# A change to a kernel

A Trainium2 kernel in Tile for eight cores. Each change is traced through the code before it is run; then its result is given, and at the end why.

## The reference

~~~python
import numpy as np
import jax
import jax.numpy as jnp
def _softmax(x, axis=-1):
    return jax.nn.softmax(x, axis=axis)
def _gelu(x):
    return jax.nn.gelu(x, approximate=True)
def _silu(x):
    return jax.nn.silu(x)
def _sigmoid(x):
    return jax.nn.sigmoid(x)
def _layernorm(x, axis=-1, eps=1e-05):
    m = jnp.mean(x, axis=axis, keepdims=True)
    v = jnp.var(x, axis=axis, keepdims=True)
    return (x - m) / jnp.sqrt(v + eps)
def _scatter_add(tgt, idx, src, axis=0):
    return tgt.at[idx].add(src)
def _segment_sum(src, seg, n):
    return jax.ops.segment_sum(src, seg, n)
kernel_name = 'mk_recurrent_d1_jaxref_r4_487fc5'
def setup_float32(seed: int=0):
    np.random.seed(seed)
    _w = jnp.asarray
    def _L0_attn_setup():
        import jax, jax.numpy as jnp
        import numpy as np
        HIDDEN = 512
        KEY = 512
        EPS = 1e-05
        key = jax.random.key(0)
        k1, k2, k3 = jax.random.split(key, 3)
        B, S = (4, 512)
        x = jax.random.normal(k1, (B, S, HIDDEN), dtype=jnp.float32)
        bq = 1.0 / np.sqrt(HIDDEN)
        qkv = jax.random.uniform(k2, (HIDDEN, KEY * 3), minval=-bq, maxval=bq, dtype=jnp.float32)
        bo = 1.0 / np.sqrt(KEY)
        o_proj = jax.random.uniform(k3, (KEY, HIDDEN), minval=-bo, maxval=bo, dtype=jnp.float32)
        gamma = jnp.ones((HIDDEN,), dtype=jnp.float32)
        beta = jnp.zeros((HIDDEN,), dtype=jnp.float32)
        return {'x': x, 'qkv': qkv, 'o_proj': o_proj, 'gamma': gamma, 'beta': beta}
    _L0_attn_in = _L0_attn_setup()
    def _L0_ffn_setup():
        import jax, jax.numpy as jnp
        import numpy as np
        E, TOP_K, D, H = (8, 2, 512, 352)
        B, S = (2, 512)
        key = jax.random.key(0)
        ks = jax.random.split(key, 8)
        x = jax.random.normal(ks[0], (B, S, D), dtype=jnp.float32)
        gate_w = jax.random.normal(ks[1], (E, D), dtype=jnp.float32) * (1.0 / np.sqrt(D))
        gate_b = jax.random.normal(ks[2], (E,), dtype=jnp.float32) * 0.01
        bias = jnp.zeros((E,), dtype=jnp.float32)
        w1 = jax.random.normal(ks[3], (E, H, D), dtype=jnp.float32) * (1.0 / np.sqrt(D))
        b1 = jax.random.normal(ks[4], (E, H), dtype=jnp.float32) * 0.01
        w2 = jax.random.normal(ks[5], (E, D, H), dtype=jnp.float32) * (1.0 / np.sqrt(H))
        b2 = jax.random.normal(ks[6], (E, D), dtype=jnp.float32) * 0.01
        return {'x': x, 'gate_w': gate_w, 'gate_b': gate_b, 'bias': bias, 'w1': w1, 'b1': b1, 'w2': w2, 'b2': b2}
    _L0_ffn_in = _L0_ffn_setup()
    _d = {'L0_attn_x': _L0_attn_in['x'], 'L0_attn_qkv': _L0_attn_in['qkv'], 'L0_attn_o_proj': _L0_attn_in['o_proj'], 'L0_attn_gamma': _L0_attn_in['gamma'], 'L0_attn_beta': _L0_attn_in['beta'], 'L0_ffn_gate_w': _L0_ffn_in['gate_w'], 'L0_ffn_gate_b': _L0_ffn_in['gate_b'], 'L0_ffn_bias': _L0_ffn_in['bias'], 'L0_ffn_w1': _L0_ffn_in['w1'], 'L0_ffn_b1': _L0_ffn_in['b1'], 'L0_ffn_w2': _L0_ffn_in['w2'], 'L0_ffn_b2': _L0_ffn_in['b2']}
    _x0 = _d['L0_attn_x']
    _d['L0_attn_x'] = jax.random.normal(jax.random.fold_in(jax.random.key(0), 1), (2, 2048, 512), dtype=_x0.dtype)
    del _x0
    return _d
def reference_float32(L0_attn_x, L0_attn_qkv, L0_attn_o_proj, L0_attn_gamma, L0_attn_beta, L0_ffn_gate_w, L0_ffn_gate_b, L0_ffn_bias, L0_ffn_w1, L0_ffn_b1, L0_ffn_w2, L0_ffn_b2):
    def _L0_attn_ref(x, qkv, o_proj, gamma, beta):
        import jax, jax.numpy as jnp
        import numpy as np
        HIDDEN = 512
        KEY = 512
        EPS = 1e-05
        residual = x
        mu = jnp.mean(x, axis=-1, keepdims=True)
        var = jnp.mean((x - mu) ** 2, axis=-1, keepdims=True)
        x_norm = (x - mu) / jnp.sqrt(var + EPS) * gamma + beta
        q = x_norm @ qkv[:, :KEY]
        k = x_norm @ qkv[:, KEY:2 * KEY]
        v = x_norm @ qkv[:, 2 * KEY:]
        scale = 1.0 / jnp.sqrt(jnp.float32(KEY))
        scores = jnp.einsum('bsk,btk->bst', q, k) * scale
        S_len = x.shape[1]
        causal = jnp.tril(jnp.ones((S_len, S_len), dtype=bool))
        scores = jnp.where(causal[None], scores, -jnp.inf)
        attn = jax.nn.softmax(scores, axis=-1)
        out = attn @ v
        out = out @ o_proj
        return out + residual
    def _L0_ffn_ref(x, gate_w, gate_b, bias, w1, b1, w2, b2):
        import jax, jax.numpy as jnp
        import numpy as np
        E, TOP_K, D, H = (8, 2, 512, 352)
        B, S = (2, 512)
        b, s, d = x.shape
        xf = x.reshape(-1, d)
        scores = xf @ gate_w.T + gate_b + bias
        top_scores, top_idx = jax.lax.top_k(scores, TOP_K)
        gates = jax.nn.softmax(top_scores, axis=-1)
        comb = jnp.sum(jax.nn.one_hot(top_idx, E, dtype=gates.dtype) * gates[..., None], axis=1)
        h = jax.nn.silu(jnp.einsum('td,ehd->teh', xf, w1) + b1)
        y = jnp.einsum('teh,edh->ted', h, w2) + b2
        out = jnp.einsum('ted,te->td', y, comb)
        return out.reshape(b, s, d)
    x = L0_attn_x
    xn = _layernorm(x, axis=-1)
    s = _L0_attn_ref(xn, L0_attn_qkv, L0_attn_o_proj, L0_attn_gamma, L0_attn_beta)
    g = _silu(_L0_ffn_ref(xn, L0_ffn_gate_w, L0_ffn_gate_b, L0_ffn_bias, L0_ffn_w1, L0_ffn_b1, L0_ffn_w2, L0_ffn_b2))
    x = x + s * g
    return x
def setup_inputs():
    return {k: jnp.asarray(v).astype(jnp.bfloat16) for k, v in setup_float32(0).items()}
def reference(**inputs):
    out = reference_float32(**{k: v.astype(jnp.float32) for k, v in inputs.items()})
    return jax.tree.map(lambda v: v.astype(jnp.bfloat16), out)
~~~

## The kernel

This version passes the check below. Parts that the changes do not touch are left out, as marked.

~~~python
import contextlib
import concourse.bass as bass
import concourse.tile as tile
from concourse import mybir
from concourse.libnrt import PhysicalAddress, get_dma_mask_from_physical, logical_to_physical_core_id
from concourse.masks import make_identity
BF = mybir.dt.bfloat16
F32 = mybir.dt.float32
I32 = mybir.dt.int32
U32 = mybir.dt.uint32
ALU = mybir.AluOpType
ACT = mybir.ActivationFunctionType
AX = mybir.AxisListType
EPS = 1e-5
AFTER = mybir.DependencyInfo(mybir.DependencyClass.Sync, mybir.DependencyReason.DATA)
CAP = 96
NH = CAP // 16
SROWS = 8 * CAP
def input_shard_spec():
    return {"L0_attn_x": ("core_a", None, None)}
def kernel(tc, ins, outs):
    nc = tc.nc
    x = ins["L0_attn_x"]
    qkv = ins["L0_attn_qkv"]
    w1_d, w2_d, b1_d, b2_d = (ins["L0_ffn_" + n] for n in ("w1", "w2", "b1", "b2"))
    out = outs[0]
    pid = nc.partition_id()
    c = pid % 4
    with contextlib.ExitStack() as es:
        P1 = es.enter_context(tc.sbuf_pool(name="one", bufs=1))
        W2 = es.enter_context(tc.sbuf_pool(name="work", bufs=2))
        W4 = es.enter_context(tc.sbuf_pool(name="work4", bufs=4))
        PT = es.enter_context(tc.psum_pool(name="ps_t", bufs=3))
        PM = es.enter_context(tc.psum_pool(name="ps_m", bufs=4))
        PV = es.enter_context(tc.psum_pool(name="ps_v", bufs=1))
        DR = es.enter_context(tc.tile_pool(name="dram", bufs=1, space=bass.MemoryType.DRAM))
        xr = [P1.tile([128, NH, 512], BF, name=f"xr{a}") for a in range(2)]
        every = P1.tile([128, 8, 2048], BF, name="every")
        wvo = P1.tile([128, 8, 5, 64], BF, name="wvo")
        ybuf = [DR.tile([SROWS + 256, 512], BF, name=f"ybuf{a}") for a in range(2)]
        stb = DR.tile([8, 32, 32], F32, name="stb")
        sbuf = [DR.tile([SROWS, 512], BF, name=f"sendbuf{a}") for a in range(2)]
        cc = es.enter_context(tc.collective(
            replica_groups=[list(range(8))], sems=12,
            shared_outs=[t[:] for t in xr] + [every[:], wvo[:], ybuf[0][:], ybuf[1][:], stb[:]]))
        xo = P1.tile([128, 4, 512], BF, name="xo")
        xk = P1.tile([128, 16, 512], BF, name="xk")
        xv = x[0].rearrange("(t p c) d -> c p t d", c=4, p=128)
        gwn = P1.tile([8, 512], BF, name="gwn")
        gb = P1.tile([128, 2, 8], BF, name="gb")
        gbet_b = P1.tile([128, 2, 4], BF, name="gbet_b")
        wqk = P1.tile([128, 4, 1024], BF, name="wqk", tag="wqk")
        wvv = P1.tile([128, 8, 512], BF, name="wvv")
        wv, wvT = wvv[:, 0:4, :], wvv[:, 4:8, :]
        wo = P1.tile([128, 4, 64], BF, name="wo")
        w1n = P1.tile([128, 3, 512], BF, name="w1n")
        w2n = P1.tile([128, 4, 352], BF, name="w2n")
        w2T = P1.tile([128, 3, 512], BF, name="w2T")
        b1b = P1.tile([128, 3], BF, name="b1b")
        def ldk(eng, t0, t1):
            eng.dma_start(out=xk[:, t0:t1, :], in_=x[0, 128 * t0:128 * t1, :].rearrange("(t p) d -> p t d", p=128))
        zt = P1.tile([128, 3, 512], BF, name="zt", tag="zt")
# ... lines 63 to 66 left out
        with tc.manual_schedule(engines={mybir.EngineType.SP}):
            for f in range(2):
                nc.sync.dma_start(out=xo[:, 2 * f:2 * f + 2, :],
                                  in_=xv[bass.ds(c, 1), :, 2 * f:2 * f + 2, :].rearrange("o p t d -> (o p) t d"))
            nc.sync.dma_start(out=gbet_b[:, 0, :], in_=ins["L0_attn_gamma"][:].rearrange("(k p) -> p k", p=128))
            nc.sync.dma_start(out=gbet_b[:, 1, :], in_=ins["L0_attn_beta"][:].rearrange("(k p) -> p k", p=128))
            nc.sync.dma_start(out=wqk[:, :, 512:1024], in_=qkv[:, 512:1024].rearrange("(k p) n -> p k n", p=128))
            nc.sync.dma_start(out=wqk[:, :, 0:512], in_=qkv[:, 0:512].rearrange("(k p) n -> p k n", p=128))
            ldk(nc.sync, 2, 4)
            nc.sync.dma_start(out=gb[:, 0, :], in_=ins["L0_ffn_gate_b"][:].unsqueeze(0).to_broadcast([128, 8]))
            nc.sync.dma_start(out=gb[:, 1, :], in_=ins["L0_ffn_bias"][:].unsqueeze(0).to_broadcast([128, 8]))
            ldk(nc.sync, 4, 8)
        ident = P1.tile([128, 128], BF, name="ident")
        make_identity(nc, ident[:])
        identf = P1.tile([128, 128], F32, name="identf")
        nc.gpsimd.tensor_copy(identf[:], ident[:])
        ones = P1.tile([128, 128], BF, name="ones")
        lstr = P1.tile([128, 128], BF, name="lstr")
# ... lines 85 to 87 left out
        io8 = P1.tile([128, 8], F32, name="io8")
        nc.gpsimd.iota(io8[:], pattern=[[1, 8]], base=0, channel_multiplier=0, allow_small_or_imprecise_dtypes=True)
        tokf = P1.tile([128, 4, 2], F32, name="tokf")
        nc.gpsimd.iota(tokf[:].rearrange("p (a t) j -> p a t j", t=2), pattern=[[0, 2], [128, 2], [0, 2]], base=SROWS, channel_multiplier=1, allow_small_or_imprecise_dtypes=True)
        big = P1.tile([128, 132], BF, name="big")
# ... lines 93 to 95 left out
        dmask = P1.tile([128, 32], BF, name="dmask")
        hT = P1.tile([128, 3, 512 * 3], BF, name="hT")
        nc.gpsimd.memset(hT[96:97, 2, :], 1.0)
        pT = P1.tile([128, 16, 512], BF, name="pT")
# ... lines 100 to 102 left out
        def tposes(srcs, n=128):
            tp = PT.tile([128, 1024], BF, name="tp")
            for i, s in enumerate(srcs):
                nc.tensor.transpose(tp[:s.shape[1], n * i:n * i + s.shape[0]], s, ident[:s.shape[0], :s.shape[0]])
            return tp[:, 0:512]
        def mvstats(src, t0, n, mv):
            for t in range(t0, t0 + n):
                st = W4.tile([128, 6], F32, name="bnst")
                nc.vector.bn_stats(st[:], src[:, t, :])
                nc.vector.bn_aggr(mv[:, t, :], st[:])
        xkT = P1.tile([128, 4, 2048], BF, name="xkT")
        def keytr(g, eng, ks=range(4), ts=range(4)):
            n = 128 * len(ts)
            c0 = 512 * g + 128 * ts[0]
            for k in ks:
                tp = tposes([xk[:, 4 * g + t, 128 * k:128 * k + 128] for t in ts])
                (eng.copy if eng is nc.scalar else eng.tensor_copy)(xkT[:, k, c0:c0 + n], tp[:, 0:n])
        def late_loads(sdi):
            ld = nc.sync.dma_start(out=wv, in_=qkv[:, 1024:1536].rearrange("(k p) n -> p k n", p=128))
            tc.add_manual_dep(ld.ins, sdi.ins.name, AFTER, reason="routing goes first")
            nc.sync.dma_start(out=wo[:], in_=ins["L0_attn_o_proj"].rearrange("(k p) (r n) -> r p k n", p=128, n=64)[bass.ds(pid, 1)]
                              .rearrange("o p k n -> (o p) k n"))
            e1 = bass.ds(pid, 1)
            nc.sync.dma_start(out=w1n[:, 0:2, :], in_=w1_d[e1, 0:256, :].rearrange("o (m p) d -> p (o m) d", p=128))
            nc.sync.dma_start(out=w1n[:96, 2, :], in_=w1_d[e1, 256:352, :].rearrange("o p d -> (o p) d"))
            nc.sync.dma_start(out=w2n[:], in_=w2_d[e1].rearrange("o (k p) h -> p (o k) h", p=128))
            nc.sync.dma_start(out=b1b[:, 0:2], in_=b1_d[e1, 0:256].rearrange("o (m p) -> p (o m)", p=128))
            nc.sync.dma_start(out=b1b[:96, 2:3], in_=b1_d[e1, 256:352].rearrange("o (m p) -> p (o m)", p=96))
            nc.sync.dma_start(out=w2T[96:97, 2, :], in_=b2_d[e1, :])
        ms = es.enter_context(contextlib.ExitStack())
        ms.enter_context(tc.manual_schedule(engines={mybir.EngineType.PE, mybir.EngineType.DVE, mybir.EngineType.Activation}))
        ACTE, DVEE = nc.scalar, nc.vector
        def busy(n):
            ps = PM.tile([128, 512], F32, name="mm")
            for _ in range(n):
                nc.tensor.matmul(ps[:], lhsT=zt[:, 0, 0:128], rhs=zt[:, 1, :], start=True, stop=True)
        busy(5)
        warm = P1.tile([128, 1], F32, name="warm")
# ... lines 141 to 143 left out
        keytr(0, ACTE, ts=(0, 1))
        busy(2)
        omv = P1.tile([128, 4, 2], F32, name="omv")
        mvstats(xo, 0, 4, omv)
        ors = P1.tile([128, 2, 4], F32, name="ors")
        DVEE.tensor_scalar(ors[:, 0, :], omv[:, :, 1], EPS, None, ALU.add)
        DVEE.tensor_scalar(ors[:, 1, :], omv[:, :, 1], 1.0 + EPS, EPS * EPS, ALU.mult, ALU.add)
        xoT = P1.tile([128, 4, 512], BF, name="xoT", tag="xoT")
# ... lines 152 to 157 left out
        gwT = P1.tile([128, 4, 8], BF, name="gwT")
        tpg = tposes([gwn[:, 128 * k:128 * k + 128] for k in range(4)], n=8)
        DVEE.tensor_copy(gwT[:].rearrange("p a b -> p (a b)"), tpg[:, :32])
        gbet = P1.tile([128, 2, 4], F32, name="gbet")
        DVEE.tensor_copy(gbet[:], gbet_b[:])
        gam, bet = gbet[:, 0, :], gbet[:, 1, :]
        DVEE.reciprocal(ors[:], ors[:])
        or1, or2 = ors[:, 0, :], ors[:, 1, :]
        ost = P1.tile([128, 2, 4], F32, name="ost")
        DVEE.tensor_copy(ost[:, 0, :], omv[:, :, 0])
        DVEE.tensor_copy(ost[:, 1, :], or2)
        zo = P1.tile([128, 4, 512], BF, name="zo", tag="zo")
        for t in range(4):
            DVEE.tensor_scalar(zo[:, t, :], xo[:, t, :], omv[:, t, 0:1], or2[:, t:t + 1], ALU.subtract, ALU.mult)
        gbs = P1.tile([128, 8], F32, name="gbs")
        busy(6)
        pst = PM.tile([128, 512], F32, name="mm")
# ... lines 175 to 177 left out
        smsg = P1.tile([32, 32], F32, name="smsg")
        smi = DVEE.tensor_copy(smsg[:], pst[:32, 0:32])
        sinc = cc.remote_dma_broadcast_einops(stb[:], smsg[:], remote_sem=cc.sems[11], repeat="R p f -> S R p f")
        cc.wait_inc(cc.sems[11], sinc, acquire=[stb[:]])
        kst = P1.tile([128, 4, 2, 4], F32, name="kst")
        with tc.manual_schedule(engines={mybir.EngineType.SP}):
            ld = nc.sync.dma_start(out=xk[:, 8:12, :], in_=x[0, 1024:1536, :].rearrange("(t p) d -> p t d", p=128))
            tc.add_manual_dep(ld.ins, smi.ins.name, AFTER, reason="the message goes first")
# ... lines 186 to 191 left out
        xn = P1.tile([128, 4, 512], BF, name="xn")
        def mkxn(t):
            DVEE.tensor_scalar(xn[:, t, :], xo[:, t, :], omv[:, t, 0:1], or1[:, t:t + 1], ALU.subtract, ALU.mult)
        def wkg(k):
            nc.gpsimd.tensor_tensor(wqk[:, k, 512:1024], wqk[:, k, 512:1024], gbet_b[:, 0, k:k + 1].to_broadcast([128, 512]), ALU.mult)
        S48 = [128, 4, 8]
        S428 = [128, 4, 2, 8]
        S42 = [128, 4, 2]
        t1 = P1.tile(S48, F32, name="t1")
        swn = P1.tile([128, 8], F32, name="swn")
        sc = P1.tile(S48, F32, name="sc")
        xqwk = P1.tile([128, 8, 512], BF, name="xqwk", tag="ya")
        xqT, wkT = xqwk[:, 0:4, :], xqwk[:, 4:8, :]
        for k in range(4):
            wkg(k)
# ... lines 207 to 214 left out
        wks = P1.tile([128, 4], F32, name="wks")
        qT = P1.tile([128, 4, 512], BF, name="qT", tag="xoT")
        def qmm(m):
            ps = PM.tile([128, 512], F32, name="mm")
            for k in range(4):
                nc.tensor.matmul(ps[:], lhsT=wqk[:, k, 128 * m:128 * m + 128], rhs=xqT[:, k, :], start=(k == 0), stop=(k == 3))
            (ACTE.copy if m % 2 == 0 else DVEE.tensor_copy)(qT[:, m, :], ps[:])
        def wktr(m):
            tp = tposes([wqk[:, t, 512 + 128 * m:512 + 128 * m + 128] for t in range(4)])
            ACTE.activation(wkT[:, m, :], tp[:], ACT.Identity, accum_out=wks[:, m:m + 1])
        qmm(0)
        pg = PM.tile([128, 512], F32, name="mm")
# ... lines 227 to 232 left out
        qmm(1)
        wktr(0)
        wktr(1)
        qmm(2)
        wktr(2)
# ... lines 238 to 243 left out
        qmm(3)
        wktr(3)
        top = P1.tile(S48, F32, name="top")
        idx = P1.tile(S48, U32, name="idx")
# ... lines 248 to 251 left out
        idf = P1.tile([128, 4, 2], F32, name="idf")
        DVEE.tensor_copy(idf[:], idx[:, :, 0:2])
        oh = P1.tile(S428, F32, name="oh")
        DVEE.tensor_tensor(oh[:], io8[:].unsqueeze(1).unsqueeze(1).to_broadcast(S428),
                           idf[:].unsqueeze(3).to_broadcast(S428), ALU.is_equal)
        msk = P1.tile(S48, BF, name="msk")
        DVEE.tensor_tensor(msk[:], oh[:, :, 0, :], oh[:, :, 1, :], ALU.add)
        DVEE.tensor_scalar(wks[:], wks[:], 1.0 / 512, None, ALU.mult)
        for k in range(4):
            DVEE.tensor_scalar(wkT[:, k, :], wkT[:, k, :], wks[:, k:k + 1], None, ALU.subtract)
        pp = PM.tile([128, 512], F32, name="mm")
# ... lines 263 to 266 left out
        tm = P1.tile(S428, F32, name="tm")
        DVEE.tensor_tensor(tm[:], oh[:], pp[:, 0:32].rearrange("p (a b) -> p a b", b=8).unsqueeze(2).to_broadcast(S428), ALU.mult)
        psel = P1.tile(S42, F32, name="psel")
        DVEE.reduce_sum(psel[:], tm[:], axis=AX.X)
        rs = P1.tile(S42, F32, name="rs")
        DVEE.scalar_tensor_tensor(rs[:], idf[:], float(CAP), psel[:], ALU.mult, ALU.add)
        ov_ = P1.tile(S42, F32, name="ov_")
        DVEE.tensor_scalar(ov_[:], psel[:], float(CAP), 4096.0, ALU.is_ge, ALU.mult)
        sidx = P1.tile(S42, I32, name="sidx")
        sdi = DVEE.tensor_tensor(sidx[:], rs[:], ov_[:], ALU.add)
        q2T = P1.tile([128, 4, 512], BF, name="q2T", tag="q2")
        def q2mm(m):
            ps = PM.tile([128, 512], F32, name="mm")
            for k in range(4):
                nc.tensor.matmul(ps[:], lhsT=wkT[:, k, 128 * m:128 * m + 128], rhs=qT[:, k, :], start=(k == 0), stop=(k == 3))
            ACTE.activation(q2T[:, m, :], ps[:], ACT.Copy, scale=float(512 ** -0.5))
        q2mm(0)
        keytr(0, DVEE, (0, 1), ts=(2, 3))
        q2mm(1)
        keytr(0, DVEE, (2, 3), ts=(2, 3))
        mkxn(0)
        mkxn(1)
        q2mm(2)
        keytr(1, ACTE, (0, 1))
        q2mm(3)
        keytr(1, DVEE, (2, 3))
# ... lines 293 to 308 left out
        bad = P1.tile([128, 4], F32, name="bad")
        gi = P1.tile(S42, F32, name="gi")
        gidx = P1.tile(S42, I32, name="gidx")
        ed = P1.tile([128, 4], F32, name="ed")
        nb = P1.tile([128, 4], F32, name="nb")
# ... lines 314 to 320 left out
        betb = P1.tile([128, 4, 128], BF, name="betb")
        DVEE.tensor_copy(betb[:], bet.unsqueeze(2).to_broadcast([128, 4, 128]))
        def score(kt):
            q0 = 32 * kt
            ps = PM.tile([128, 512], F32, name="mm")
            for k in range(4):
                nc.tensor.matmul(ps[:, q0:], lhsT=xkT[:, k, 128 * kt:128 * kt + 128], rhs=q2T[:, k, q0:],
                                 start=(k == 0), stop=(k == 3))
            ACTE.activation(pT[:, kt, q0:], ps[:, q0:], ACT.Exp, scale=kst[:, kt % 4, 1, kt // 4:kt // 4 + 1])
        def mask(kt):
            DVEE.tensor_tensor(pT[:, kt, 32 * kt:32 * kt + 32], pT[:, kt, 32 * kt:32 * kt + 32], dmask[:], ALU.mult)
        DVEE.tensor_copy(dmask[:], big[:, bass.ds(c, 128)].rearrange("p (j s) -> p j s", s=4)[:, :, 0])
        w1T = P1.tile([128, 4, 352], BF, name="w1T")
        def wvtr(k):
            tp = tposes([wv[:, t, 128 * k:128 * k + 128] for t in range(4)])
            DVEE.tensor_copy(wvT[:, k, :], tp[:])
        def w1tr(k):
            tp = tposes([w1n[:(128 if m < 2 else 96), m, 128 * k:128 * k + 128] for m in range(3)])
            DVEE.tensor_copy(w1T[:, k, :], tp[:, :352])
        gg = P1.tile([128, 2, 4], F32, name="gg")
        gw_ = P1.tile([128, 2, 4], F32, name="gw_")
# ... lines 342 to 349 left out
        psv = PV.tile([128, 512], F32, name="psv")
        for kt in range(16):
# ... lines 352 to 358 left out
            elif kt < 12:
                wvtr(kt - 8)
            else:
                w1tr(kt - 12)
                for k in range(4):
                    nc.tensor.matmul(psv[:, 64 * (kt - 12):64 * (kt - 12) + 64], lhsT=wvT[:, k, 128 * (kt - 12):128 * (kt - 12) + 128],
                                     rhs=wo[:, k, :], start=(k == 0), stop=(k == 3))
        mask(14)
        mask(15)
        wvs = P1.tile([128, 5, 64], BF, name="wvs")
        wvu = P1.tile([128, 4, 64], BF, name="wvu")
        ACTE.copy(wvu[:].rearrange("p k c -> p (k c)"), psv[:, 0:256])
        psum = P1.tile([128, 512], F32, name="psum")
        nc.gpsimd.tensor_copy(psum[:], pT[:, 0, :])
        for kt in range(1, 16):
            nc.gpsimd.tensor_tensor(psum[:, 32 * kt:], psum[:, 32 * kt:], pT[:, kt, 32 * kt:], ALU.add)
        ACTE.activation(warm[:], warm[:], ACT.Silu)
        rl = P1.tile([128, 4], F32, name="rl")
        lp = PV.tile([128, 512], F32, name="psv")
        psb = P1.tile([128, 512], BF, name="psb")
        nc.gpsimd.tensor_copy(psb[:], psum[:])
        def sums():
            for t in range(4):
                nc.tensor.matmul(lp[:, t:t + 1], lhsT=psb[:, 128 * t:128 * t + 128], rhs=ones[:, 0:1], start=True, stop=True)
        flag_i = P1.tile([1, 1], I32, name="flag_i")
        flb = P1.tile([128, 4], BF, name="flb")
        def flags():
            nc.vector.reciprocal(rl[:], lp[:, 0:4])
            fl = P1.tile([128, 4], F32, name="fl")
            nc.vector.tensor_scalar(fl[:], lp[:, 0:4], 1e-20, None, ALU.is_gt)
            nc.vector.scalar_tensor_tensor(fl[:], lp[:, 0:4], 1e30, fl[:], ALU.is_lt, ALU.mult)
            nc.vector.tensor_tensor(flb[:], bad[:], fl[:], ALU.subtract)
        def flag():
            fp = PM.tile([128, 512], F32, name="mm")
            nc.tensor.matmul(fp[:1, 0:4], lhsT=ones[:, 0:1], rhs=flb[:], start=True, stop=True)
            fi = P1.tile([1, 1], F32, name="fi")
            nc.vector.reduce_sum(fi[:], fp[:1, 0:4], axis=AX.X)
            nc.vector.tensor_scalar(flag_i[:], fi[:], 512.0, None, ALU.add)
        z = xk
        def norm(kts):
            for kt in kts:
                nc.vector.tensor_scalar(z[:, kt, :], xk[:, kt, :], kst[:, kt % 4, 0, kt // 4:kt // 4 + 1],
                                        kst[:, kt % 4, 1, kt // 4:kt // 4 + 1], ALU.subtract, ALU.mult)
        for a in range(2):
            cc.wait_inc(cc.sems[a], inc, acquire=[xr[a][:]])
        yv = [ybuf[a][0:SROWS, :].rearrange("(p h) d -> p h d", h=NH) for a in range(2)]
        res = P1.tile([128, 4, 512], BF, name="res", tag="zo")
        HC = 128 * NH
        xgTs = [None, None]
        def xtr(a, ks=range(4)):
            if xgTs[a] is None:
                xgTs[a] = W2.tile([128, 4, HC], BF, name="xgT")
            xgT = xgTs[a]
            for k in ks:
                tp = PT.tile([128, 1024], BF, name="tp")
                for h in range(NH):
                    nc.tensor.transpose(tp[:, 128 * h:128 * h + 128], xr[a][:, h, 128 * k:128 * k + 128], ident[:])
                (nc.scalar.copy if k == (3, 1)[a] else nc.vector.tensor_copy)(xgT[:, k, :], tp[:, 0:HC])
        def w2tr():
            for m in range(3):
                n = 128 if m < 2 else 96
                tp = tposes([w2n[:, k, 128 * m:128 * m + n] for k in range(4)])
                (nc.scalar.copy if m % 2 else nc.vector.tensor_copy)(w2T[:n, m, :], tp[:n, 0:512])
        def ffn1(a):
            xgT = xgTs[a]
            for m in range(3):
                n = 128 if m < 2 else 96
                for f in range(2):
                    fs = slice(HC // 2 * f, HC // 2 * f + HC // 2)
                    ps = PM.tile([128, 512], F32, name="mm")
                    for k in range(4):
                        nc.tensor.matmul(ps[:n, 0:HC // 2], lhsT=w1T[:, k, 128 * m:128 * m + n], rhs=xgT[:, k, fs],
                                         start=(k == 0), stop=(k == 3))
                    nc.scalar.activation(hT[:n, m, HC * a + fs.start:HC * a + fs.stop], ps[:n, 0:HC // 2], ACT.Silu, bias=b1[:n, m:m + 1])
        def ffn2(a, y, hs):
            for h in hs:
                ps = PM.tile([128, 512], F32, name="mm")
                for m in range(3):
                    n = 128 if m < 2 else 97
                    nc.tensor.matmul(ps[:], lhsT=hT[:n, m, HC * a + 128 * h:HC * a + 128 * h + 128], rhs=w2T[:n, m, :],
                                     start=(m == 0), stop=(m == 2))
                (nc.scalar.copy if h % 2 else nc.vector.tensor_copy)(y[:, h, :], ps[:])
        def ret(a, y, hs, sem):
            return cc.remote_dma_broadcast_einops(yv[a][:, hs, :], y[:, hs, :], remote_sem=sem, rearrange="R (S p) h d -> S (R p) h d")
        xtr(0)
        DVEE.tensor_tensor(wvs[:, 0:4, :], psv[:, 0:256].rearrange("p (k c) -> p k c", c=64),
                           gam.unsqueeze(2).to_broadcast([128, 4, 64]), ALU.mult)
        ps = PM.tile([128, 512], F32, name="mm")
        for k in range(4):
            nc.tensor.matmul(ps[:, 0:64], lhsT=betb[:, k, :], rhs=wvu[:, k, :], start=(k == 0), stop=(k == 3))
        nc.scalar.copy(wvs[:, 4, :], ps[:, 0:64])
# ... lines 450 to 452 left out
        b1 = P1.tile([128, 3], F32, name="b1")
# ... lines 454 to 456 left out
        norm(range(10))
        cc.wait_inc(cc.sems[10], vinc, acquire=[wvo[:]])
        yA = P1.tile([128, NH, 512], BF, name="yA", tag="ya")
        ffn2(0, yA, (0, 1))
# ... lines 461 to 471 left out
        for t in range(4):
            nc.vector.tensor_tensor(res[:, t, :].rearrange("p (r c) -> p r c", c=64),
                                    xn[:, t, :].rearrange("p (r c) -> p r c", c=64), wvo[:, :, 4, :], ALU.add)
        ms.close()
        flag = nc.values_load(flag_i[0:1, 0:1], min_val=0, max_val=1024)
        with tc.If(flag != 0, preferred_fallthrough_block=False):
# ... lines 478 to 481 left out
            sS = P1.tile([128, 2048], F32, name="sS", tag="wqk")
            pr = W2.tile([128, 2048], BF, name="pr", tag="xgT")
            mx = P1.tile([128, 2], F32, name="mx")
# ... lines 485 to 487 left out
            xnT = W2.tile([128, 4, 512], BF, name="xnT", tag="xgT")
            with tc.For_i(0, 4, 1, hint_engines=()) as t:
                for kb in range(4):
                    ps = PT.tile([128, 512], F32, name="tp")
# ... lines 492 to 506 left out
            comb = P1.tile([128, 4, 8], F32, name="comb")
            nc.vector.tensor_tensor(oh[:], oh[:], gg[:].rearrange("p j t -> p t j").unsqueeze(3).to_broadcast(S428), ALU.mult)
            nc.vector.tensor_tensor(comb[:], oh[:, :, 0, :], oh[:, :, 1, :], ALU.add)
            acc = P1.tile([128, 4, 512], F32, name="acc", tag="wqk")
            w1e = P1.tile([128, 3, 512], BF, name="w1e", tag="xoT")
            w2e = P1.tile([128, 4, 384], BF, name="w2e", tag="zt")
            w1m = W2.tile([128, 4, 128], BF, name="w1m", tag="oT")
            w2m = W2.tile([128, 512], BF, name="w2m", tag="oT")
            b2e = P1.tile([128, 512], BF, name="b2e")
            b1eb = P1.tile([128, 3], BF, name="b1eb")
            b1e = P1.tile([128, 3], F32, name="b1e")
            hm = P1.tile([128, 512], BF, name="hm")[:]
# ... lines 519 to 522 left out
            with tc.For_i(0, 8, 1, hint_engines=()) as e:
# ... lines 524 to 533 left out
                with tc.For_i(0, 3, 1, hint_engines=()) as m:
# ... lines 535 to 538 left out
                    ps = PT.tile([128, 512], F32, name="tp")
# ... lines 540 to 542 left out
                    for t in range(4):
                        ps = PT.tile([128, 512], F32, name="tp")
                        nc.tensor.matmul(ps[:], lhsT=hm[:, 128 * t:128 * t + 128], rhs=w2m[:], start=True, stop=True)
                        nc.vector.scalar_tensor_tensor(acc[:, t, :], ps[:], comb[:, t, ee], acc[:, t, :], ALU.mult, ALU.add)
            accb = W2.tile([128, 4, 512], BF, name="accb", tag="xgT")
# ... lines 548 to 550 left out
        mines = [P1.tile([128, 512], BF, name=f"mine{t}") for t in range(4)]
        ygs, gts, oTs = [], [None] * 4, [None] * 4
        def gather(t):
                a = t // 2
                yg = [W4.tile([128, 512], BF, name=f"yg{j}") for j in range(2)]
                for j in range(2):
                    nc.gpsimd.indirect_dma_start(
                        out=yg[j][:], out_offset=None, in_=ybuf[a][:, :],
                        in_offset=bass.IndirectOffsetOnAxis(ap=gidx[:, t, j:j + 1].bitcast(U32), axis=0))
                ygs.append(yg)
        def pv(t, ms=range(4)):
            if oTs[t] is None:
                oTs[t] = W2.tile([128, 512], BF, name="oT")
            ps = PT.tile([128, 512], F32, name="tp")
            for i, m in enumerate(ms):
                for kt in range(4 * t + 4):
                    q0 = max(0, 32 * (kt - 4 * t))
                    nc.tensor.matmul(ps[:, 128 * i + q0:128 * i + 128], lhsT=z[:, kt, 128 * m:128 * m + 128],
                                     rhs=pT[:, kt, 128 * t + q0:128 * t + 128], start=(kt == 0), stop=(kt == 4 * t + 3))
            nc.scalar.copy(oTs[t][:, 128 * ms[0]:128 * ms[-1] + 128], ps[:, 0:128 * len(ms)])
        def proj(t, nh=1):
            w = 512 // nh
            pss = [PM.tile([128, 512], F32, name="mm") for _ in range(nh)]
            for ks in ((0, 1), (2, 3)):
                for i, ps in enumerate(pss):
                    for k in ks:
                        nc.tensor.matmul(ps[:, 0:w].rearrange("p (r c) -> p r c", c=64), lhsT=oTs[t][:, 128 * k:128 * k + 128],
                                         rhs=wvo[:, 8 // nh * i:8 // nh * i + 8 // nh, k, :], start=(k == 0), stop=(k == 3))
# ... lines 579 to 586 left out
        def gate(t):
            yg = ygs[t]
            nc.vector.tensor_scalar(yg[0][:], yg[0][:], gw_[:, 0, t:t + 1], None, ALU.mult)
            nc.vector.scalar_tensor_tensor(yg[1][:], yg[1][:], gw_[:, 1, t:t + 1], yg[0][:], ALU.mult, ALU.add)
            gts[t] = W4.tile([128, 512], BF, name="gt")
        def act(t):
            nc.scalar.activation(gts[t][:], ygs[t][1][:], ACT.Silu)
        yB = P1.tile([128, NH, 512], BF, name="yB", tag="wqk")
        with tc.manual_schedule(engines={mybir.EngineType.PE, mybir.EngineType.DVE, mybir.EngineType.Activation, mybir.EngineType.Pool}):
            cc.wait_inc(cc.sems[2], rinc, acquire=[ybuf[0][:]])
            gather(0)
            gather(1)
# ... lines 599 to 609 left out
            rinc2 = ret(1, yB, slice(4, 6), cc.sems[4])
            cc.wait_inc(cc.sems[3], rinc, acquire=[ybuf[1][:]])
            cc.wait_inc(cc.sems[4], rinc2, acquire=[ybuf[1][:]])
            gather(2)
            gather(3)
# ... lines 615 to 629 left out
        for arm in tc.SwitchCoreId([mybir.EngineType.Pool, mybir.EngineType.SP], n=128):
# ... lines 631 to 640 left out
            else:
                cc.wait_entry_barrier(synchronizes=[every[:]])
                tot = sum(bin(get_dma_mask_from_physical(phys[r], phys[0])).count("1") for r in range(1, 8))
                for i, (t, f0, f1) in enumerate(pieces):
                    fs = slice(512 * t + f0, 512 * t + f1)
                    nc.sync.dma_start(out=ov[t, :, 0, 0, f0:f1], in_=mines[t][:, f0:f1])
                    cc.wait_inc(cc.sems[5 + i], tot, acquire=[every[:, :, fs]])
                    nc.sync.dma_start(out=ov[t, :, 0, 1:4, f0:f1], in_=every[:, 1:4, fs])
                    nc.sync.dma_start(out=ov[t, :, 1, :, f0:f1], in_=every[:, 4:8, fs])
~~~

## The check

Each version is built for the chip and then run in the instruction-level simulator with its race detector on. The run must end, and the outputs must be finite and agree with the reference within bounds. A version can fail by a data race, a semaphore race, a deadlock, NaN or inf, wrong values, a read of memory that it has not written, or a refusal by the build. The simulator fills memory that was never written with NaN and refuses most reads of bytes that still belong to an earlier tile. Tile gives a tile its slot at its first write; tiles of one tag take their slots in the order in which the code first writes them, while other ready work may be reordered; a deadlock over slots is found when the kernel is built.

## Change 1, to the kernel above

~~~diff
--- before.py
+++ after.py
@@ -26,6 +26,7 @@
     out = outs[0]
     pid = nc.partition_id()
     c = pid % 4
+    hb = pid // 4
     with contextlib.ExitStack() as es:
         P1 = es.enter_context(tc.sbuf_pool(name="one", bufs=1))
         W2 = es.enter_context(tc.sbuf_pool(name="work", bufs=2))
@@ -36,23 +37,31 @@
         DR = es.enter_context(tc.tile_pool(name="dram", bufs=1, space=bass.MemoryType.DRAM))
         xr = [P1.tile([128, NH, 512], BF, name=f"xr{a}") for a in range(2)]
         every = P1.tile([128, 8, 2048], BF, name="every")
-        wvo = P1.tile([128, 8, 5, 64], BF, name="wvo")
+        wvo = P1.tile([128, 8, 3, 128], BF, name="wvo")
+        wqk_ = P1.tile([128, 4096], BF, name="wqk", tag="wqk")
+        gq = wqk_[:, 0:2080].rearrange("p (r f) -> p r f", f=260)
         ybuf = [DR.tile([SROWS + 256, 512], BF, name=f"ybuf{a}") for a in range(2)]
         stb = DR.tile([8, 32, 32], F32, name="stb")
         sbuf = [DR.tile([SROWS, 512], BF, name=f"sendbuf{a}") for a in range(2)]
         cc = es.enter_context(tc.collective(
-            replica_groups=[list(range(8))], sems=12,
-            shared_outs=[t[:] for t in xr] + [every[:], wvo[:], ybuf[0][:], ybuf[1][:], stb[:]]))
+            replica_groups=[list(range(8))], sems=13,
+            shared_outs=[t[:] for t in xr] + [every[:], wvo[:], gq, ybuf[0][:], ybuf[1][:], stb[:]]))
         xo = P1.tile([128, 4, 512], BF, name="xo")
         xk = P1.tile([128, 16, 512], BF, name="xk")
         xv = x[0].rearrange("(t p c) d -> c p t d", c=4, p=128)
         gwn = P1.tile([8, 512], BF, name="gwn")
         gb = P1.tile([128, 2, 8], BF, name="gb")
         gbet_b = P1.tile([128, 2, 4], BF, name="gbet_b")
-        wqk = P1.tile([128, 4, 1024], BF, name="wqk", tag="wqk")
+        wqn = W2.tile([128, 2, 512], BF, name="wqn", tag="xgT")
+        wqT = W2.tile([128, 4, 256], BF, name="wqT", tag="xgT")
+        xqk = P1.tile([128, 6, 512], BF, name="xqk", tag="ya")
+        wkn = xqk[:, 4, :]
+        wkT = xqk[:, 5, :].rearrange("p (h j) -> p h j", j=128)
+        gsel_b = P1.tile([128, 5], BF, name="gsel_b")
+        gsel = P1.tile([128, 5], F32, name="gsel")
         wvv = P1.tile([128, 8, 512], BF, name="wvv")
-        wv, wvT = wvv[:, 0:4, :], wvv[:, 4:8, :]
-        wo = P1.tile([128, 4, 64], BF, name="wo")
+        wv, wvT = wvv[:, 0:2, :], wvv[:, 2:4, :].rearrange("p a (h d) -> p (a h) d", d=256)
+        wo = P1.tile([128, 4, 128], BF, name="wo")
         w1n = P1.tile([128, 3, 512], BF, name="w1n")
         w2n = P1.tile([128, 4, 352], BF, name="w2n")
         w2T = P1.tile([128, 3, 512], BF, name="w2T")
@@ -65,14 +74,16 @@
         ldk(nc.scalar, 0, 2)
         nc.scalar.dma_start(out=gwn[:], in_=ins["L0_ffn_gate_w"][:, :])
         with tc.manual_schedule(engines={mybir.EngineType.SP}):
+            gv, bv = ins["L0_attn_gamma"], ins["L0_attn_beta"]
+            nc.sync.dma_start(out=wkn, in_=qkv.rearrange("(r p) n -> r p n", p=128)[bass.ds(c, 1), :, 512:1024].rearrange("o p n -> (o p) n"))
+            nc.sync.dma_start(out=gsel_b[:, 0:1], in_=gv[:].rearrange("(r p) -> p r", p=128)[:, bass.ds(c, 1)])
+            nc.sync.dma_start(out=wqn[:], in_=qkv.rearrange("(r k p) n -> r p k n", p=128, k=2)[bass.ds(hb, 1), :, :, 0:512].rearrange("o p k n -> (o p) k n"))
             for f in range(2):
                 nc.sync.dma_start(out=xo[:, 2 * f:2 * f + 2, :],
                                   in_=xv[bass.ds(c, 1), :, 2 * f:2 * f + 2, :].rearrange("o p t d -> (o p) t d"))
-            nc.sync.dma_start(out=gbet_b[:, 0, :], in_=ins["L0_attn_gamma"][:].rearrange("(k p) -> p k", p=128))
-            nc.sync.dma_start(out=gbet_b[:, 1, :], in_=ins["L0_attn_beta"][:].rearrange("(k p) -> p k", p=128))
-            nc.sync.dma_start(out=wqk[:, :, 512:1024], in_=qkv[:, 512:1024].rearrange("(k p) n -> p k n", p=128))
-            nc.sync.dma_start(out=wqk[:, :, 0:512], in_=qkv[:, 0:512].rearrange("(k p) n -> p k n", p=128))
             ldk(nc.sync, 2, 4)
+            nc.sync.dma_start(out=gbet_b[:, 0, :], in_=gv[:].rearrange("(k p) -> p k", p=128))
+            nc.sync.dma_start(out=gbet_b[:, 1, :], in_=bv[:].rearrange("(k p) -> p k", p=128))
             nc.sync.dma_start(out=gb[:, 0, :], in_=ins["L0_ffn_gate_b"][:].unsqueeze(0).to_broadcast([128, 8]))
             nc.sync.dma_start(out=gb[:, 1, :], in_=ins["L0_ffn_bias"][:].unsqueeze(0).to_broadcast([128, 8]))
             ldk(nc.sync, 4, 8)
@@ -118,10 +129,12 @@
                 tp = tposes([xk[:, 4 * g + t, 128 * k:128 * k + 128] for t in ts])
                 (eng.copy if eng is nc.scalar else eng.tensor_copy)(xkT[:, k, c0:c0 + n], tp[:, 0:n])
         def late_loads(sdi):
-            ld = nc.sync.dma_start(out=wv, in_=qkv[:, 1024:1536].rearrange("(k p) n -> p k n", p=128))
+            ld = nc.sync.dma_start(out=wv, in_=qkv.rearrange("(r k p) n -> r p k n", p=128, k=2)[bass.ds(hb, 1), :, :, 1024:1536].rearrange("o p k n -> (o p) k n"))
             tc.add_manual_dep(ld.ins, sdi.ins.name, AFTER, reason="routing goes first")
-            nc.sync.dma_start(out=wo[:], in_=ins["L0_attn_o_proj"].rearrange("(k p) (r n) -> r p k n", p=128, n=64)[bass.ds(pid, 1)]
+            nc.sync.dma_start(out=wo[:], in_=ins["L0_attn_o_proj"].rearrange("(k p) (r n) -> r p k n", p=128, n=128)[bass.ds(c, 1)]
                               .rearrange("o p k n -> (o p) k n"))
+            for i, v in enumerate((gv, bv)):
+                nc.sync.dma_start(out=gsel_b[:, 1 + 2 * i:3 + 2 * i], in_=v[:].rearrange("(r k p) -> p r k", p=128, k=2)[:, bass.ds(hb, 1), :].rearrange("p o k -> p (o k)"))
             e1 = bass.ds(pid, 1)
             nc.sync.dma_start(out=w1n[:, 0:2, :], in_=w1_d[e1, 0:256, :].rearrange("o (m p) d -> p (o m) d", p=128))
             nc.sync.dma_start(out=w1n[:96, 2, :], in_=w1_d[e1, 256:352, :].rearrange("o p d -> (o p) d"))
@@ -142,7 +155,24 @@
         DVEE.memset(warm[:], 1.0)
         ACTE.activation(warm[:], warm[:], ACT.Sqrt)
         keytr(0, ACTE, ts=(0, 1))
-        busy(2)
+        DVEE.tensor_copy(gsel[:, 0:1], gsel_b[:, 0:1])
+        DVEE.tensor_scalar(wkn, wkn, gsel[:, 0:1], None, ALU.mult)
+        tp = tposes([wkn[:, 128 * k:128 * k + 128] for k in range(4)])
+        DVEE.tensor_copy(xqk[:, 5, :], tp[:])
+        for i in range(2):
+            tp = tposes([wqn[:, kk, 128 * h:128 * h + 128] for h in (2 * i, 2 * i + 1) for kk in range(2)])
+            ACTE.copy(wqT[:, 2 * i:2 * i + 2, :].rearrange("p h d -> p (h d)"), tp[:])
+        busy(1)
+        gqs = P1.tile([128, 260], BF, name="gqs")
+        ps = PM.tile([128, 512], F32, name="mm")
+        for kk in range(2):
+            for h in range(4):
+                nc.tensor.matmul(ps[:, 128 * kk:128 * kk + 128], lhsT=wqT[:, h, 128 * kk:128 * kk + 128], rhs=wkT[:, h, :],
+                                 start=(h == 0), stop=(h == 3))
+        for kk in range(2):
+            ACTE.activation(gqs[:, 128 * kk:128 * kk + 128], ps[:, 128 * kk:128 * kk + 128], ACT.Identity,
+                            accum_out=gqs[:, 256 + 2 * kk:258 + 2 * kk].bitcast(F32))
+        qinc = cc.remote_dma_broadcast_einops(gq, gqs[:], remote_sem=cc.sems[12], repeat="R p f -> S p R f")
         omv = P1.tile([128, 4, 2], F32, name="omv")
         mvstats(xo, 0, 4, omv)
         ors = P1.tile([128, 2, 4], F32, name="ors")
@@ -170,7 +200,7 @@
         for t in range(4):
             DVEE.tensor_scalar(zo[:, t, :], xo[:, t, :], omv[:, t, 0:1], or2[:, t:t + 1], ALU.subtract, ALU.mult)
         gbs = P1.tile([128, 8], F32, name="gbs")
-        busy(6)
+        keytr(0, ACTE, ts=(2, 3))
         pst = PM.tile([128, 512], F32, name="mm")
         for i in range(4):
             nc.tensor.matmul(pst[:32, 8 * i:8 * i + 8], lhsT=identf[:, 32 * i:32 * i + 32],
@@ -200,10 +230,7 @@
         t1 = P1.tile(S48, F32, name="t1")
         swn = P1.tile([128, 8], F32, name="swn")
         sc = P1.tile(S48, F32, name="sc")
-        xqwk = P1.tile([128, 8, 512], BF, name="xqwk", tag="ya")
-        xqT, wkT = xqwk[:, 0:4, :], xqwk[:, 4:8, :]
-        for k in range(4):
-            wkg(k)
+        xqT = xqk[:, 0:4, :]
         for f in range(2):
             fs = slice(256 * f, 256 * f + 256)
             for k in range(4):
@@ -212,17 +239,8 @@
                     ACTE.activation(xqT[:, k, fs], tp[:, 0:256], ACT.Identity, bias=bet[:, k:k + 1], scale=gam[:, k:k + 1])
                 else:
                     DVEE.tensor_scalar(xqT[:, k, fs], tp[:, 0:256], gam[:, k:k + 1], bet[:, k:k + 1], ALU.mult, ALU.add)
-        wks = P1.tile([128, 4], F32, name="wks")
-        qT = P1.tile([128, 4, 512], BF, name="qT", tag="xoT")
-        def qmm(m):
-            ps = PM.tile([128, 512], F32, name="mm")
-            for k in range(4):
-                nc.tensor.matmul(ps[:], lhsT=wqk[:, k, 128 * m:128 * m + 128], rhs=xqT[:, k, :], start=(k == 0), stop=(k == 3))
-            (ACTE.copy if m % 2 == 0 else DVEE.tensor_copy)(qT[:, m, :], ps[:])
-        def wktr(m):
-            tp = tposes([wqk[:, t, 512 + 128 * m:512 + 128 * m + 128] for t in range(4)])
-            ACTE.activation(wkT[:, m, :], tp[:], ACT.Identity, accum_out=wks[:, m:m + 1])
-        qmm(0)
+        keytr(1, ACTE, (0, 1))
+        keytr(1, DVEE, (2, 3))
         pg = PM.tile([128, 512], F32, name="mm")
         for k in range(4):
             nc.tensor.matmul(pg[:, 0:8], lhsT=ones[:], rhs=gwT[:, k, :], start=(k == 0), stop=(k == 3))
@@ -230,19 +248,21 @@
             for k in range(4):
                 nc.tensor.matmul(pg[:, 8 + 8 * t:16 + 8 * t], lhsT=xoT[:, k, 128 * t:128 * t + 128], rhs=gwT[:, k, :],
                                  start=(k == 0), stop=(k == 3))
-        qmm(1)
-        wktr(0)
-        wktr(1)
-        qmm(2)
-        wktr(2)
         DVEE.tensor_tensor(gbs[:], gb[:, 0, :], gb[:, 1, :], ALU.add)
         DVEE.tensor_copy(swn[:], pg[:, 0:8])
         DVEE.tensor_tensor(t1[:], swn[:].unsqueeze(1).to_broadcast(S48), omv[:, :, 0:1].to_broadcast(S48), ALU.mult)
         DVEE.tensor_tensor(sc[:], pg[:, 8:40].rearrange("p (a b) -> p a b", b=8), t1[:], ALU.subtract)
         DVEE.tensor_tensor(sc[:], sc[:], or1.unsqueeze(2).to_broadcast(S48), ALU.mult)
         DVEE.tensor_tensor(sc[:], sc[:], gbs[:].unsqueeze(1).to_broadcast(S48), ALU.add)
-        qmm(3)
-        wktr(3)
+        cc.wait_inc(cc.sems[12], qinc, acquire=[gq])
+        wks = P1.tile([128, 2, 2], F32, name="wks")
+        gqv = gq.rearrange("p (h m) f -> p h m f", h=2)
+        DVEE.reduce_sum(wks[:], gqv[:, :, :, 256:260].bitcast(F32).rearrange("p h m k -> p h k m"), axis=AX.X)
+        DVEE.tensor_scalar(wks[:], wks[:], 1.0 / 512, None, ALU.mult)
+        for h in range(2):
+            for kk in range(2):
+                v = gqv[:, h, :, 128 * kk:128 * kk + 128]
+                DVEE.tensor_scalar(v, v, wks[:, h, kk:kk + 1], None, ALU.subtract)
         top = P1.tile(S48, F32, name="top")
         idx = P1.tile(S48, U32, name="idx")
         for t in range(4):
@@ -256,9 +276,6 @@
                            idf[:].unsqueeze(3).to_broadcast(S428), ALU.is_equal)
         msk = P1.tile(S48, BF, name="msk")
         DVEE.tensor_tensor(msk[:], oh[:, :, 0, :], oh[:, :, 1, :], ALU.add)
-        DVEE.tensor_scalar(wks[:], wks[:], 1.0 / 512, None, ALU.mult)
-        for k in range(4):
-            DVEE.tensor_scalar(wkT[:, k, :], wkT[:, k, :], wks[:, k:k + 1], None, ALU.subtract)
         pp = PM.tile([128, 512], F32, name="mm")
         for t in range(4):
             for u in range(t - t % 2, t + 1):
@@ -278,18 +295,12 @@
         def q2mm(m):
             ps = PM.tile([128, 512], F32, name="mm")
             for k in range(4):
-                nc.tensor.matmul(ps[:], lhsT=wkT[:, k, 128 * m:128 * m + 128], rhs=qT[:, k, :], start=(k == 0), stop=(k == 3))
+                nc.tensor.matmul(ps[:], lhsT=gqv[:, k // 2, m, 128 * (k % 2):128 * (k % 2) + 128], rhs=xqT[:, k, :], start=(k == 0), stop=(k == 3))
             ACTE.activation(q2T[:, m, :], ps[:], ACT.Copy, scale=float(512 ** -0.5))
-        q2mm(0)
-        keytr(0, DVEE, (0, 1), ts=(2, 3))
-        q2mm(1)
-        keytr(0, DVEE, (2, 3), ts=(2, 3))
+        for m in range(4):
+            q2mm(m)
         mkxn(0)
         mkxn(1)
-        q2mm(2)
-        keytr(1, ACTE, (0, 1))
-        q2mm(3)
-        keytr(1, DVEE, (2, 3))
         mkxn(2)
         mkxn(3)
         with tc.manual_schedule(engines={mybir.EngineType.SP}):
@@ -318,8 +329,7 @@
         DVEE.tensor_tensor(gi[:], gi[:], bad[:].unsqueeze(2).to_broadcast(S42), ALU.mult)
         DVEE.tensor_scalar(nb[:], bad[:], -1.0, 1.0, ALU.mult, ALU.add)
         DVEE.tensor_tensor(gidx[:], gi[:], rs[:], ALU.add)
-        betb = P1.tile([128, 4, 128], BF, name="betb")
-        DVEE.tensor_copy(betb[:], bet.unsqueeze(2).to_broadcast([128, 4, 128]))
+        betb = P1.tile([128, 2, 128], BF, name="betb")
         def score(kt):
             q0 = 32 * kt
             ps = PM.tile([128, 512], F32, name="mm")
@@ -331,9 +341,9 @@
             DVEE.tensor_tensor(pT[:, kt, 32 * kt:32 * kt + 32], pT[:, kt, 32 * kt:32 * kt + 32], dmask[:], ALU.mult)
         DVEE.tensor_copy(dmask[:], big[:, bass.ds(c, 128)].rearrange("p (j s) -> p j s", s=4)[:, :, 0])
         w1T = P1.tile([128, 4, 352], BF, name="w1T")
-        def wvtr(k):
-            tp = tposes([wv[:, t, 128 * k:128 * k + 128] for t in range(4)])
-            DVEE.tensor_copy(wvT[:, k, :], tp[:])
+        def wvtr(i):
+            tp = tposes([wv[:, kk, 128 * h:128 * h + 128] for h in (2 * i, 2 * i + 1) for kk in range(2)])
+            DVEE.tensor_copy(wvT[:, 2 * i:2 * i + 2, :].rearrange("p h d -> p (h d)"), tp[:])
         def w1tr(k):
             tp = tposes([w1n[:(128 if m < 2 else 96), m, 128 * k:128 * k + 128] for m in range(3)])
             DVEE.tensor_copy(w1T[:, k, :], tp[:, :352])
@@ -356,19 +366,24 @@
                 mask(kt - 2)
             if kt < 8:
                 keytr(2 + kt // 4, DVEE, (kt % 4,))
-            elif kt < 12:
+            elif kt < 10:
                 wvtr(kt - 8)
-            else:
+            elif kt == 10:
+                DVEE.tensor_copy(gsel[:, 1:5], gsel_b[:, 1:5])
+                DVEE.tensor_copy(betb[:], gsel[:, 3:5].unsqueeze(2).to_broadcast([128, 2, 128]))
+            elif kt >= 12:
                 w1tr(kt - 12)
-                for k in range(4):
-                    nc.tensor.matmul(psv[:, 64 * (kt - 12):64 * (kt - 12) + 64], lhsT=wvT[:, k, 128 * (kt - 12):128 * (kt - 12) + 128],
-                                     rhs=wo[:, k, :], start=(k == 0), stop=(k == 3))
+                if kt < 14:
+                    kk = kt - 12
+                    for h in range(4):
+                        nc.tensor.matmul(psv[:, 128 * kk:128 * kk + 128], lhsT=wvT[:, h, 128 * kk:128 * kk + 128],
+                                         rhs=wo[:, h, :], start=(h == 0), stop=(h == 3))
         mask(14)
         mask(15)
-        wvs = P1.tile([128, 5, 64], BF, name="wvs")
-        wvu = P1.tile([128, 4, 64], BF, name="wvu")
+        wvs = P1.tile([128, 3, 128], BF, name="wvs")
+        wvu = P1.tile([128, 2, 128], BF, name="wvu")
         ACTE.copy(wvu[:].rearrange("p k c -> p (k c)"), psv[:, 0:256])
-        psum = P1.tile([128, 512], F32, name="psum")
+        psum = P1.tile([128, 512], F32, name="psum", tag="psum")
         nc.gpsimd.tensor_copy(psum[:], pT[:, 0, :])
         for kt in range(1, 16):
             nc.gpsimd.tensor_tensor(psum[:, 32 * kt:], psum[:, 32 * kt:], pT[:, kt, 32 * kt:], ALU.add)
@@ -441,12 +456,12 @@
         def ret(a, y, hs, sem):
             return cc.remote_dma_broadcast_einops(yv[a][:, hs, :], y[:, hs, :], remote_sem=sem, rearrange="R (S p) h d -> S (R p) h d")
         xtr(0)
-        DVEE.tensor_tensor(wvs[:, 0:4, :], psv[:, 0:256].rearrange("p (k c) -> p k c", c=64),
-                           gam.unsqueeze(2).to_broadcast([128, 4, 64]), ALU.mult)
+        DVEE.tensor_tensor(wvs[:, 0:2, :], psv[:, 0:256].rearrange("p (k c) -> p k c", c=128),
+                           gsel[:, 1:3].unsqueeze(2).to_broadcast([128, 2, 128]), ALU.mult)
         ps = PM.tile([128, 512], F32, name="mm")
-        for k in range(4):
-            nc.tensor.matmul(ps[:, 0:64], lhsT=betb[:, k, :], rhs=wvu[:, k, :], start=(k == 0), stop=(k == 3))
-        nc.scalar.copy(wvs[:, 4, :], ps[:, 0:64])
+        for k in range(2):
+            nc.tensor.matmul(ps[:, 0:128], lhsT=betb[:, k, :], rhs=wvu[:, k, :], start=(k == 0), stop=(k == 1))
+        nc.scalar.copy(wvs[:, 2, :], ps[:, 0:128])
         vinc = cc.remote_dma_broadcast_einops(wvo[:].rearrange("p r k c -> p r (k c)"), wvs[:].rearrange("p k c -> p (k c)"), remote_sem=cc.sems[10],
                                               repeat="R p f -> S p R f")
         w2tr()
@@ -469,9 +484,10 @@
         rinc = ret(0, yA, slice(0, NH), cc.sems[2])
         norm(range(10, 16))
         ffn1(1)
+        bvo = P1.tile([128, 4, 128], BF, name="bvo", tag="psum")
+        nc.vector.tensor_tensor(bvo[:], wvo[:, 0:4, 2, :], wvo[:, 4:8, 2, :], ALU.add)
         for t in range(4):
-            nc.vector.tensor_tensor(res[:, t, :].rearrange("p (r c) -> p r c", c=64),
-                                    xn[:, t, :].rearrange("p (r c) -> p r c", c=64), wvo[:, :, 4, :], ALU.add)
+            nc.vector.tensor_tensor(res[:, t, :], xn[:, t, :], bvo[:].rearrange("p r c -> p (r c)"), ALU.add)
         ms.close()
         flag = nc.values_load(flag_i[0:1, 0:1], min_val=0, max_val=1024)
         with tc.If(flag != 0, preferred_fallthrough_block=False):
@@ -574,8 +590,9 @@
             for ks in ((0, 1), (2, 3)):
                 for i, ps in enumerate(pss):
                     for k in ks:
-                        nc.tensor.matmul(ps[:, 0:w].rearrange("p (r c) -> p r c", c=64), lhsT=oTs[t][:, 128 * k:128 * k + 128],
-                                         rhs=wvo[:, 8 // nh * i:8 // nh * i + 8 // nh, k, :], start=(k == 0), stop=(k == 3))
+                        r0 = 4 * (k // 2) + 4 // nh * i
+                        nc.tensor.matmul(ps[:, 0:w].rearrange("p (r c) -> p r c", c=128), lhsT=oTs[t][:, 128 * k:128 * k + 128],
+                                         rhs=wvo[:, r0:r0 + 4 // nh, k % 2, :], start=(k == 0), stop=(k == 3))
             s = ygs[t][1]
             sl = [slice(w * i, w * i + w) for i in range(nh)]
             for i, ps in enumerate(pss):
~~~

### Trace

1. The hunks in order.
 - `hb = pid // 4` joins `c`.
 - `wvo` becomes [128,8,3,128]. `wqk_` [128,4096] takes tag `wqk`, its first 2080 columns being `gq` [128,8,260]; `sems=13`; `gq` joins `shared_outs`.
 - `wqn` and `wqT` take tag `xgT`; `xqk` [128,6,512] takes tag `ya` and holds `wkn`, `wkT` and later `xqT`; `gsel_b`, `gsel`, `wv`, `wvT` and `wo` are new or reshaped.
 - SP loads slices by `c` and `hb`; `late_loads` does too.
 - A new early block forms a block of G = Wq·(γWk)ᵀ in `gqs` and broadcasts it on `sems[12]`.
 - `busy` calls go, `keytr` moves earlier, `qmm`, `wktr` and `qT` go; a wait on `sems[12]`, a mean sum and an in-place subtraction come in.
 - `q2mm` reads `gqv`; `betb`, `wvtr`, `psv`, `wvs`, `bvo` (tag `psum`) and `proj` change shape.

2. G, load side. Core r has hb = r//4 and c = r%4. `wkn` takes rows 128c..128c+127 of the K columns, `wqn` rows 256hb+128kk+p of the Q columns. γ for block c arrives by `gsel_b[:, 0:1]`, is copied to F32, and scales `wkn` per partition. Core 0 has Q rows 0..255 and K rows 0..127; core 5 has 256..511 and 128..255; core 7 has 256..511 and 384..511. All 8 pairs are distinct and cover G.

3. G, transposes. Block k of `tp` goes to `xqk[:, 5, 128k:]`, which `wkT` views as (h j), so `wkT[:, h, j]` has K column 128h+p. For i=0 the list is (h0,kk0),(h0,kk1),(h1,kk0),(h1,kk1), matching `(h d)` with d=256; i=1 fills h=2,3. The product contracts over p and h and leaves [dq, dk]. Both operands are bf16 in SBUF, with 128 output columns.

4. PSUM in that block: two groups share one bank. Does the second `start` ruin the first? The kk=0 group ends at h=3 before kk=1 begins, and the PSUM page of the Trainium skill says `first_mm` clears bits, not data. Columns 0..127 survive. The two ACT reads follow all eight matmuls in the code, and the tile's dependences order them per bank.

5. `gqs` is 260 bf16 wide. The activations write 0..127 and 128..255; `accum_out` writes 256..257 and 258..259 as one F32 each, at bytes 512 and 516, aligned to 4. So no byte of the broadcast source is unwritten. ACT may write SBUF F32 here, and the ACT chain adds in fp32.

6. Does the receiver read the same layout? The pattern `S p R f` puts sender r at `gq[:, r, :]`. `gqv` splits r as (h m), so h=hb and m=c. The row step is 520 bytes, a multiple of 4, so the F32 view has step 130 and two values. The input of `reduce_sum` is p h k m reduced over m, giving [128,2,2], F32. The sum over four c blocks is the sum over all 512 dk; times 1/512 it is the row mean of G. Previously the mean over dk was removed from each row of `wkT`; G is linear in that, so the result is equal apart from rounding.

7. `q2mm(m)`: k=0 reads h=0, columns 0..127; k=1 h=0, 128..255; k=2 h=1, 0..127; k=3 h=1, 128..255. With `xqT[:, k, :]` that contracts dq block k. Output partitions are dk block m, as `q2T[:, m, :]` needs for `xkT`. The rounding of `qT` is replaced by that of G, both bf16, a similar error.

8. Semaphores. `sems[12]` exists with 13 allocated. It is used once: `qinc` is what the wait expects, and the printed uses of the others are 0..4, 5+i, 10 and 11. Could `5+i` reach 12? It would already have met 10 or 11 in the earlier version, and `pieces` is left out and unchanged. Can the cores block each other? Each send depends on its own loads and on PE, DVE and ACT work ahead of the wait in each manual queue; nothing before it needs a peer's `gq`. No cycle appears.

9. May peers' data reach `gq` while that slot has another owner? `wqk_` is the first tile of tag `wqk`, and no local write precedes the broadcast. The local in-place subtraction comes after `acquire=[gq]`, by which time all senders have landed. The later users, `sS`, `acc` and `yB`, are written after the last `q2mm` read, and Tile orders the release. A tile in `shared_outs` with a reused tag is new here; whether `collective` holds the slot to its end is not visible.

10. Tag `xgT` has two slots: `wqn`, then `wqT`, then the two `xgT` of 6144 bytes. The former are last read by the early PE work, so `xtr(0)` and `xtr(1)` can take them. Tag `ya`: `xqk` is 6144 bytes, equal to `yA`, last read by `q2mm`. Rows 4 and 5 are not overwritten by `xqT`, which has rows 0..3. Tag `xoT` loses `qT`, leaving `xoT` and `w1e`.

11. `bvo` takes the slot of `psum`. The last printed reader is `nc.gpsimd.tensor_copy(psb[:], psum[:])`, long before. It is 1024 bytes in a 2048-byte slot. Space overall: `wvo` +1024, `wo` +512, `wvs` +128, `gqs` 520, against `ya` −2048 and `betb` −512; no growth.

12. V path. `wv` holds rows 256hb+128kk+p; `wvtr(0)` and `wvtr(1)` run at kt=8 and 9 and fill `wvT` for h=0..3. At kt=12 and 13 `psv` columns 0..127 and 128..255 are written, the 256 that `wvu` and `wvs` read. `gsel` columns 1..4 are written at kt=10 from γ (1,2) and β (3,4) blocks of hb, before `betb` and `wvs` need them. `late_loads` issues those DMAs alongside `wv`.

13. β term: the broadcast product yields the half sum over hb in all partitions; `wvo[:, 0:4, 2, :]` plus `wvo[:, 4:8, 2, :]` adds the halves, laid out as (r c) = 512 columns. `res` receives it once.

14. `proj`, nh=1: k=0 gives r0=0, slot 0; k=1 r0=0, slot 1; k=2 r0=4, slot 0; k=3 r0=4, slot 1. With nh=2, i=1, k=3: r0=6, rows 6..7, 256 columns. The rest of `proj` is left out; its printed indices agree.

15. Removed names: `wkg` still names `wqk`, but its calls are gone and a Python body is resolved only when called. The moved `keytr` calls cover tiles 2,3 of group 0 and all of group 1 before `score(0)`; SP loads xk 2..7 ahead. The left-out lines of the `If` arm cannot be checked for `psum` or `wvo`.

16. Weighing: algebra, indices, coverage and waits all close. The riskiest new access is the remote write into `gq` in a shared tag; `cc.wait_inc(cc.sems[12], qinc, acquire=[gq])` closes it before the first local read or reuse. The residue is builder behaviour over a reused shared slot. The forecast is a pass.

Verdict before the run: it passes the check (chance of passing: 77 in 100).

### Result

The version produced NaN or inf.

~~~text
concourse.bass_interp.WorkerFailure: Worker process crashed during simulation: 1 (exit code 1), 3 (exit code 1), 8 (exit code 1)
Worker 1 raised bass_rust.NonfiniteError: gqs_253 has 1 nan elements, 0.0030048076923076925%
(The other workers' errors are in this exception's `raised`, and on stderr.)
~~~

## Trying a fix

The message counts 1 NaN in `gqs`; its percentage is 1/33280, and 33280 = 128 × 260, so the tile is counted as bf16. `accum_out=gqs[:, 256 + 2 * kk:258 + 2 * kk].bitcast(F32)` puts an F32 sum over two bf16 elements. The sum's low 16 bits are arbitrary mantissa bits, and read as bf16 they are NaN for 254 of 65536 patterns: about one hit in a core's 256 sums. A NaN in a product would also spoil its G column element, so more than one element. The change's packed accumulator output and the bf16 broadcast set it off. The repair sends finite bf16 values and keeps the mean's precision: each sum goes as a rounded part and its remainder in the same four columns, and the receiver adds both. The only other printed reading of such packed sums is that `reduce_sum`, mended too.

~~~diff
--- before.py
+++ after.py
@@ -165,4 +165,5 @@
         busy(1)
         gqs = P1.tile([128, 260], BF, name="gqs")
+        gss = P1.tile([128, 2], F32, name="gss")
         ps = PM.tile([128, 512], F32, name="mm")
         for kk in range(2):
@@ -172,5 +173,8 @@
         for kk in range(2):
             ACTE.activation(gqs[:, 128 * kk:128 * kk + 128], ps[:, 128 * kk:128 * kk + 128], ACT.Identity,
-                            accum_out=gqs[:, 256 + 2 * kk:258 + 2 * kk].bitcast(F32))
+                            accum_out=gss[:, kk:kk + 1])
+        gsv = gqs[:, 256:260].rearrange("p (k s) -> p k s", s=2)
+        DVEE.tensor_copy(gsv[:, :, 0], gss[:])
+        DVEE.tensor_tensor(gsv[:, :, 1], gss[:], gsv[:, :, 0], ALU.subtract)
         qinc = cc.remote_dma_broadcast_einops(gq, gqs[:], remote_sem=cc.sems[12], repeat="R p f -> S p R f")
         omv = P1.tile([128, 4, 2], F32, name="omv")
@@ -258,5 +262,8 @@
         wks = P1.tile([128, 2, 2], F32, name="wks")
         gqv = gq.rearrange("p (h m) f -> p h m f", h=2)
-        DVEE.reduce_sum(wks[:], gqv[:, :, :, 256:260].bitcast(F32).rearrange("p h m k -> p h k m"), axis=AX.X)
+        gsr = P1.tile([128, 8, 2], F32, name="gsr")
+        gsp = gq[:, :, 256:260].rearrange("p r (k s) -> p r k s", s=2)
+        DVEE.tensor_tensor(gsr[:], gsp[:, :, :, 0], gsp[:, :, :, 1], ALU.add)
+        DVEE.reduce_sum(wks[:], gsr[:].rearrange("p (h m) k -> p h k m", h=2), axis=AX.X)
         DVEE.tensor_scalar(wks[:], wks[:], 1.0 / 512, None, ALU.mult)
         for h in range(2):
~~~

All 260 columns of `gqs` now hold converted, finite bf16 numbers, so neither the source nor the received `gq` has NaN patterns. Rounded part plus remainder keeps about 16 bits of each sum, ample for a mean. New are 72 bytes per partition before padding and two DVE operations before the send, which wait only on local work. Untested risk stays with the shared `wqk` slot and anything that the early stop hid. Chance of passing: 77 in 100.

The patched version passed the check.

The pass confirms that finite bf16 parts clear the message and that the shared `wqk` slot holds; it does not show which instruction was refused, and the patched version was not run on a chip. The patch only quiets the check: the values that it sends in place of the packed sums serve the same mean. It gives up the exact F32 row sums for about 16 bits, and adds one DVE addition at the receiver. No other printed place needs mending.

## Why change 1 failed

The deciding rule is read from the message, which counts the elements of `gqs` in bf16: F32 bits laid in a bf16 tile have to be finite as bf16 pairs too wherever they are checked in that dtype. Before the change the sums in `wks` were declared F32, and no message carried them. On a chip these bytes would be copied unchanged and read as F32, so only the checker objects.

The trace in hindsight. Step 5 had the line in hand and stopped at "no byte of the broadcast source is unwritten" and byte alignment. It asked whether the bytes were written, and never what they are as values of the declared type. A bitcast on the write does not govern how a later reader sees the bytes: `qinc` sends `gqs[:]` with no bitcast, a BF operand that includes columns 256 to 259. Step 6 repeated the omission at the receiver, where only `reduce_sum` takes the F32 view of `gq`.

Step 16 therefore named the wrong risk: the shared tag of `gq`. The patched version keeps that tag and broadcasts into it, so step 9's doubt was no fault in the simulator. Step 8 speaks as though the wait stands in an engine's queue; `cc.wait_inc` holds this core's later accesses of `gq`, which still covers the reads for the sums, the subtraction and `q2mm`, so its conclusion and step 9's ordering of the local accesses stand.

To carry over. When a message packs F32 values into a bf16 tile through a bitcast, check every operand that later names those columns without the bitcast: this simulator tests them as bf16 and can find NaN in mantissa bits.
